# Causal masking of the transposed layer-0 attention scores moved from a PE mask matmul to an in-place GpSimd select on the probabilities

A Trainium2 kernel in raw Bass, reviewed for correctness before it was run.

## The reference

~~~python
import numpy as np
import jax
import jax.numpy as jnp
def _softmax(x, axis=-1):
    return jax.nn.softmax(x, axis=axis)
def _gelu(x):
    return jax.nn.gelu(x, approximate=True)
def _silu(x):
    return jax.nn.silu(x)
def _sigmoid(x):
    return jax.nn.sigmoid(x)
def _layernorm(x, axis=-1, eps=1e-05):
    m = jnp.mean(x, axis=axis, keepdims=True)
    v = jnp.var(x, axis=axis, keepdims=True)
    return (x - m) / jnp.sqrt(v + eps)
def _scatter_add(tgt, idx, src, axis=0):
    return tgt.at[idx].add(src)
def _segment_sum(src, seg, n):
    return jax.ops.segment_sum(src, seg, n)
kernel_name = 'mk_adaln_d2_jaxref_r8_0a7223'
def setup_inputs(seed: int=0):
    np.random.seed(seed)
    _w = jnp.asarray
    def _L0_attn_setup():
        import jax, jax.numpy as jnp
        import numpy as np
        import math
        D_MODEL = 256
        N_HEADS = 16
        HEAD_DIM = D_MODEL // N_HEADS
        key = jax.random.key(seed)
        k1, k2, k3, k4 = jax.random.split(key, 4)
        bs, seq = (2, 256)
        x = jax.random.normal(k1, (bs, seq, D_MODEL), dtype=jnp.float32)
        scale_q = 1.0 / math.sqrt(D_MODEL)
        Wq = jax.random.uniform(k2, (D_MODEL, D_MODEL), jnp.float32, -scale_q, scale_q)
        Wkv = jax.random.uniform(k3, (2 * HEAD_DIM, D_MODEL), jnp.float32, -scale_q, scale_q)
        Wo = jax.random.uniform(k4, (D_MODEL, D_MODEL), jnp.float32, -scale_q, scale_q)
        return {'x': x, 'Wq': Wq, 'Wkv': Wkv, 'Wo': Wo}
    _L0_attn_in = _L0_attn_setup()
    def _L0_ffn_setup():
        import jax, jax.numpy as jnp
        import numpy as np
        TOP_K = 8
        key = jax.random.key(seed)
        k1, k2, k3 = jax.random.split(key, 3)
        B, S, H, E = (4, 512, 256, 64)
        hidden_states = jax.random.normal(k1, (B, S, H), dtype=jnp.float32)
        router_weight = jax.random.normal(k2, (E, H), dtype=jnp.float32)
        router_bias = jnp.zeros((E,), dtype=jnp.float32)
        expert_bias = jax.random.normal(k3, (E, H), dtype=jnp.float32) * 0.1
        return {'hidden_states': hidden_states, 'router_weight': router_weight, 'router_bias': router_bias, 'expert_bias': expert_bias}
    _L0_ffn_in = _L0_ffn_setup()
    _L0_c = _w((lambda *s: np.random.randn(*s).astype(np.float32) * 0.05)(4, 256))
    _L0_wmod = _w((lambda *s: np.random.randn(*s).astype(np.float32) * 0.05)(256, 6 * 256) * 256 ** (-0.5))
    def _L1_attn_setup():
        import jax, jax.numpy as jnp
        import numpy as np
        N_HEADS = 16
        HEAD_DIM = 128
        D_MODEL = 256
        EPS = 1e-05
        def _rmsnorm(x, w):
            rms = jnp.sqrt(jnp.mean(x * x, axis=-1, keepdims=True) + EPS)
            return x / rms * w
        key = jax.random.key(seed)
        ks = jax.random.split(key, 8)
        B, T = (4, 256)
        s = D_MODEL ** (-0.5)
        return {'x': jax.random.normal(ks[0], (B, T, D_MODEL), dtype=jnp.float32), 'Wq': jax.random.normal(ks[1], (N_HEADS * HEAD_DIM, D_MODEL), dtype=jnp.float32) * s, 'Wk': jax.random.normal(ks[2], (N_HEADS * HEAD_DIM, D_MODEL), dtype=jnp.float32) * s, 'Wv': jax.random.normal(ks[3], (N_HEADS * HEAD_DIM, D_MODEL), dtype=jnp.float32) * s, 'Wo': jax.random.normal(ks[4], (D_MODEL, N_HEADS * HEAD_DIM), dtype=jnp.float32) * s, 'gq': jnp.ones((HEAD_DIM,), dtype=jnp.float32), 'gk': jnp.ones((HEAD_DIM,), dtype=jnp.float32)}
    _L1_attn_in = _L1_attn_setup()
    def _L1_ffn_setup():
        import jax, jax.numpy as jnp
        import numpy as np
        HIDDEN = 256
        INTER = 688
        LUT_SIZE = 16
        def _ghost_linear(x, idx, lut):
            w = lut[idx]
            return jnp.einsum('bsh,oh->bso', x, w)
        key = jax.random.key(seed)
        k_x, k_lut, k_g, k_u, k_d = jax.random.split(key, 5)
        x = jax.random.normal(k_x, (2, 512, HIDDEN), dtype=jnp.float32)
        lut = jax.random.normal(k_lut, (LUT_SIZE,), dtype=jnp.float32) * 0.02
        gate_idx = jax.random.randint(k_g, (INTER, HIDDEN), 0, LUT_SIZE, dtype=jnp.int32)
        up_idx = jax.random.randint(k_u, (INTER, HIDDEN), 0, LUT_SIZE, dtype=jnp.int32)
        down_idx = jax.random.randint(k_d, (HIDDEN, INTER), 0, LUT_SIZE, dtype=jnp.int32)
        return {'x': x, 'lut': lut, 'gate_idx': gate_idx, 'up_idx': up_idx, 'down_idx': down_idx}
    _L1_ffn_in = _L1_ffn_setup()
    _L1_c = _w((lambda *s: np.random.randn(*s).astype(np.float32) * 0.05)(4, 256))
    _L1_wmod = _w((lambda *s: np.random.randn(*s).astype(np.float32) * 0.05)(256, 6 * 256) * 256 ** (-0.5))
    _d = {'L0_attn_x': _L0_attn_in['x'], 'L0_attn_Wq': _L0_attn_in['Wq'], 'L0_attn_Wkv': _L0_attn_in['Wkv'], 'L0_attn_Wo': _L0_attn_in['Wo'], 'L0_ffn_router_weight': _L0_ffn_in['router_weight'], 'L0_ffn_router_bias': _L0_ffn_in['router_bias'], 'L0_ffn_expert_bias': _L0_ffn_in['expert_bias'], 'L0_c': _L0_c, 'L0_wmod': _L0_wmod, 'L1_attn_Wq': _L1_attn_in['Wq'], 'L1_attn_Wk': _L1_attn_in['Wk'], 'L1_attn_Wv': _L1_attn_in['Wv'], 'L1_attn_Wo': _L1_attn_in['Wo'], 'L1_attn_gq': _L1_attn_in['gq'], 'L1_attn_gk': _L1_attn_in['gk'], 'L1_ffn_lut': _L1_ffn_in['lut'], 'L1_ffn_gate_idx': _L1_ffn_in['gate_idx'], 'L1_ffn_up_idx': _L1_ffn_in['up_idx'], 'L1_ffn_down_idx': _L1_ffn_in['down_idx'], 'L1_c': _L1_c, 'L1_wmod': _L1_wmod}
    _x0 = _d['L0_attn_x']
    _d['L0_attn_x'] = jax.random.normal(jax.random.fold_in(jax.random.key(seed), 1), (4, 512, 256), dtype=_x0.dtype)
    del _x0
    return _d
def reference(L0_attn_x, L0_attn_Wq, L0_attn_Wkv, L0_attn_Wo, L0_ffn_router_weight, L0_ffn_router_bias, L0_ffn_expert_bias, L0_c, L0_wmod, L1_attn_Wq, L1_attn_Wk, L1_attn_Wv, L1_attn_Wo, L1_attn_gq, L1_attn_gk, L1_ffn_lut, L1_ffn_gate_idx, L1_ffn_up_idx, L1_ffn_down_idx, L1_c, L1_wmod):
    def _L0_attn_ref(x, Wq, Wkv, Wo):
        import jax, jax.numpy as jnp
        import numpy as np
        import math
        D_MODEL = 256
        N_HEADS = 16
        HEAD_DIM = D_MODEL // N_HEADS
        bs, seq, _ = x.shape
        q = x @ Wq.T
        kv = x @ Wkv.T
        k, v = jnp.split(kv, 2, axis=-1)
        q = q.reshape(bs, seq, N_HEADS, HEAD_DIM).transpose(0, 2, 1, 3)
        attn = jnp.einsum('bhqd,bkd->bhqk', q, k) / math.sqrt(HEAD_DIM)
        causal = jnp.tril(jnp.ones((seq, seq), dtype=bool))
        attn = jnp.where(causal[None, None], attn, jnp.float32(-1000000000.0))
        attn = jax.nn.softmax(attn, axis=-1)
        out = jnp.einsum('bhqk,bkd->bhqd', attn, v)
        out = out.transpose(0, 2, 1, 3).reshape(bs, seq, D_MODEL)
        return out @ Wo.T
    def _L0_ffn_ref(hidden_states, router_weight, router_bias, expert_bias):
        import jax, jax.numpy as jnp
        import numpy as np
        TOP_K = 8
        B, S, H = hidden_states.shape
        flat = hidden_states.reshape(B * S, H)
        logits = jnp.einsum('th,eh->te', flat, router_weight) + router_bias
        scores = jax.nn.softmax(logits, axis=-1)
        topk_w, topk_idx = jax.lax.top_k(scores, TOP_K)
        gathered_bias = expert_bias[topk_idx]
        out = flat * jnp.sum(topk_w, axis=-1, keepdims=True) + jnp.einsum('tk,tkh->th', topk_w, gathered_bias)
        return out.reshape(B, S, H)
    def _L1_attn_ref(x, Wq, Wk, Wv, Wo, gq, gk):
        import jax, jax.numpy as jnp
        import numpy as np
        N_HEADS = 16
        HEAD_DIM = 128
        D_MODEL = 256
        EPS = 1e-05
        def _rmsnorm(x, w):
            rms = jnp.sqrt(jnp.mean(x * x, axis=-1, keepdims=True) + EPS)
            return x / rms * w
        B, T, _ = x.shape
        H, hd = (N_HEADS, HEAD_DIM)
        q = (x @ Wq.T).reshape(B, T, H, hd)
        k = (x @ Wk.T).reshape(B, T, H, hd)
        v = (x @ Wv.T).reshape(B, T, H, hd)
        q = _rmsnorm(q, gq)
        k = _rmsnorm(k, gk)
        q = q.transpose(0, 2, 1, 3)
        k = k.transpose(0, 2, 1, 3)
        v = v.transpose(0, 2, 1, 3)
        scale = hd ** (-0.5)
        scores = jnp.einsum('bhqd,bhkd->bhqk', q, k) * scale
        q_idx = jnp.arange(T)[:, None]
        k_idx = jnp.arange(T)[None, :]
        mask = k_idx > q_idx
        scores = jnp.where(mask[None, None], -jnp.inf, scores)
        attn = jax.nn.softmax(scores.astype(jnp.float32), axis=-1).astype(q.dtype)
        out = jnp.einsum('bhqk,bhkd->bhqd', attn, v)
        out = out.transpose(0, 2, 1, 3).reshape(B, T, H * hd)
        return out @ Wo.T
    def _L1_ffn_ref(x, lut, gate_idx, up_idx, down_idx):
        import jax, jax.numpy as jnp
        import numpy as np
        HIDDEN = 256
        INTER = 688
        LUT_SIZE = 16
        def _ghost_linear(x, idx, lut):
            w = lut[idx]
            return jnp.einsum('bsh,oh->bso', x, w)
        gate = _ghost_linear(x, gate_idx, lut)
        up = _ghost_linear(x, up_idx, lut)
        h = jax.nn.silu(gate) * up
        return _ghost_linear(h, down_idx, lut)
    x = L0_attn_x
    mod = (_silu(L0_c) @ L0_wmod).reshape(L0_c.shape[0], 6, 1, -1)
    sa, ca, ga, sb, cb, gb = (mod[:, 0], mod[:, 1], mod[:, 2], mod[:, 3], mod[:, 4], mod[:, 5])
    ga = (2 * (ga >= 0) - 1) * jnp.maximum(jnp.abs(ga), 0.25)
    gb = (2 * (gb >= 0) - 1) * jnp.maximum(jnp.abs(gb), 0.25)
    h = _layernorm(x, axis=-1) * (1 + ca) + sa
    x = x + ga * _L0_attn_ref(h, L0_attn_Wq, L0_attn_Wkv, L0_attn_Wo)
    h = _layernorm(x, axis=-1) * (1 + cb) + sb
    x = x + gb * _L0_ffn_ref(h, L0_ffn_router_weight, L0_ffn_router_bias, L0_ffn_expert_bias)
    mod = (_silu(L1_c) @ L1_wmod).reshape(L1_c.shape[0], 6, 1, -1)
    sa, ca, ga, sb, cb, gb = (mod[:, 0], mod[:, 1], mod[:, 2], mod[:, 3], mod[:, 4], mod[:, 5])
    ga = (2 * (ga >= 0) - 1) * jnp.maximum(jnp.abs(ga), 0.25)
    gb = (2 * (gb >= 0) - 1) * jnp.maximum(jnp.abs(gb), 0.25)
    h = _layernorm(x, axis=-1) * (1 + ca) + sa
    x = x + ga * _L1_attn_ref(h, L1_attn_Wq, L1_attn_Wk, L1_attn_Wv, L1_attn_Wo, L1_attn_gq, L1_attn_gk)
    h = _layernorm(x, axis=-1) * (1 + cb) + sb
    x = x + gb * _L1_ffn_ref(h, L1_ffn_lut, L1_ffn_gate_idx, L1_ffn_up_idx, L1_ffn_down_idx)
    return x
_drawn_inputs = setup_inputs
def setup_inputs(seed=0):
    import zlib
    import numpy as np
    out = dict(_drawn_inputs(seed))
    spreads = {'L0_ffn_router_bias': (0.0, 2.0), 'L1_attn_gq': (1.0, 0.6), 'L1_attn_gk': (1.0, 0.6)}
    factors = {'L0_attn_Wq': 8.0,
     'L0_attn_Wkv': 4.256,
     'L0_attn_Wo': 4.024,
     'L1_ffn_lut': 5.586,
     'L0_ffn_router_weight': 2.878,
     'L0_ffn_expert_bias': 2.845}
    for name, (base, spread) in spreads.items():
        noise = np.random.default_rng([zlib.crc32(name.encode()), seed]).standard_normal(out[name].shape)
        drawn = base * np.exp(spread * noise) if base else spread * noise
        out[name] = jnp.asarray(drawn.astype(out[name].dtype))
    for name, factor in factors.items():
        out[name] = (out[name] * factor).astype(out[name].dtype)
    return out
~~~

## The kernel before

This version passed the check below.

Parts that the change does not touch are left out, as marked.

~~~python
from contextlib import ExitStack
import concourse.bass as bass
from concourse import mybir
F32 = mybir.dt.float32
F32R = mybir.dt.float32r
BF16 = mybir.dt.bfloat16
I32 = mybir.dt.int32
ALU = mybir.AluOpType
ACT = mybir.ActivationFunctionType
AX = mybir.AxisListType
P = 128
NB = 4
SEQ = 512
QT = SEQ // P
D = 256
KT = D // P
NH = 16
HD0 = 16
HD1 = 128
HG = 4
NG = NH // HG
ITEMS = HG * QT
ITEMS0 = NH * QT
NE = 64
TOPK = 8
INTER = 688
MT = -(-INTER // P)
LAST = INTER - (MT - 1) * P
LUT = 16
PIECE = INTER // 2
NMOD = 6
SA, CA, GA, SB, CB, GB = range(NMOD)
NEWTON = 3
NORM_PARTS = 5 + NEWTON
NORM_MODS = ((0, CA, SA), (0, CB, SB), (1, CA, SA), (1, CB, SB))
GA0, GB0, GA1, GB1, GC0, GS0 = range(6)
EPS = 1e-5
NEG = -1e30
Q_SLOT = (0, 0, 0, 1, 1, 2)
K_SLOT = (0, 1, 2, 0, 1, 0)
SLOTS = len(Q_SLOT)
SHIFT = SLOTS * HD0
UNITS = tuple((j, h, n) for j, n in enumerate((1, 1, 2, 4)) for h in range(0, HG, n))
GU = len(UNITS)
SLOTS0 = NG * GU
ENDS = {max(u for u in range(GU) if UNITS[u][0] == j): j for j in range(QT)}
ENDS_FIRST = min(ENDS)
NMP = 2
ROWS0 = SHIFT + NMP
TURN = 16
S_BANKS = (0, 1, 4)
VALUE = TURN + 2
PRE = SLOTS0
AFTER = SLOTS0 + VALUE + 1
CHAIN = 49
VW = 32
LAG1 = 3
SCORE_BANKS = (3, 4, 2)
class Chain:
    def __init__(self, eng, sem):
        self.eng, self.sem, self.base, self.n = eng, sem, 0, 0
    def begin(self, base):
        self.base, self.n = base, 0
    def mark(self, ins):
        self.n += 1
        ins.then_inc(self.sem, 1)
    def wait(self):
        self.eng.wait_ge(self.sem, self.base + self.n)
    def step(self, ins):
        self.mark(ins)
# ... lines 71 to 83 left out
def build(nc, a, out):
    x_v = a["x"].rearrange("b (t p) d -> p (b t) d", p=P)
    out_v = out.rearrange("b (t p) d -> p (b t) d", p=P)
    q_parts = nc.dram_tensor("q_parts", (3, D, NB * SEQ), BF16).ap()
    h1_saved = nc.dram_tensor("h1_saved", (NB, P, 2 * KT * SEQ), F32).ap()
    gates = nc.dram_tensor("gates", (6, 1, NB * D), F32).ap()
    wffn_saved = nc.dram_tensor("wffn_saved", (P, 2 * KT * INTER + MT * D), F32).ap()
    with ExitStack() as top:
        sems = {}
        def sem(name):
            if name not in sems:
                sems[name] = top.enter_context(nc.semaphore(name))
            return sems[name]
        def sb(stack, name, shape, dt=F32):
            return stack.enter_context(nc.sbuf_tensor(name, shape, dt))
        bank = [top.enter_context(nc.psum_tensor(f"bank{i}", [P, 512], F32)) for i in range(8)]
        x = sb(top, "x", [P, NB * QT, D])
        gate1 = sb(top, "gate1", [P, 2, NB, D])
        modc = sb(top, "modc", [P, 2, 4, KT, NB])
        identf = sb(top, "identf", [P, P])
        identb = sb(top, "identb", [P, P], BF16)
        maskb = sb(top, "maskb", [P, 1, P], BF16)
        maskT = sb(top, "maskT", [P, 1, P], BF16)
        pad = sb(top, "pad", [P, 96])
        hN = sb(top, "hN", [P, QT, D])
        hH = sb(top, "hH", [P, KT, SEQ], F32R)
        hL = sb(top, "hL", [P, KT, SEQ], F32R)
        hF = sb(top, "hF", [P, KT, SEQ])
        gqk = sb(top, "gqk", [P, 3])
        stats = sb(top, "stats", [P, NB * QT, 6])
        mv = sb(top, "mv", [P, NB * QT, 2])
        sm = sb(top, "sm", [P, 4, 2 * ITEMS])
        negmax = sb(top, "negmax", [P, ITEMS0])
        sums = sb(top, "sums", [P, ITEMS0])
        rsum = sb(top, "rsum", [P, ITEMS0])
        probs = sb(top, "probs", [P, 4, SEQ])
        ytmp = sb(top, "ytmp", [P, 2, D])
        lut1 = sb(top, "lut1", [P, LUT])
        s0 = ExitStack()
        wmod = sb(s0, "wmod", [P, 2, KT, NMOD * D])
# ... lines 124 to 146 left out
        WQ, WK, WV, WO, WR = (slice(o, o + n) for o, n in
# ... lines 148 to 215 left out
        class Norm:
            def __init__(self, name, which, xn, hf, small):
                self.which, self.xn, self.hf, self.small = which, xn, hf, small
                self.st, self.h, self.tp, self.hm, self.hi, self.lo = (
                    sem(f"{name}_{w}") for w in ("st", "h", "tp", "hm", "hi", "lo"))
            def dve_part(self, part, dve, ch, b, tiles=QT, at=0, carry=False):
                v, t, y, nb = (self.small[:, i, at:at + tiles] for i in range(4))
                half = lambda i: slice(i * tiles // 2, (i + 1) * tiles // 2)
# ... lines 224 to 242 left out
                else:
                    ch.wait()
                    dve.scalar_tensor_tensor(out=nb, in0=mv[:, 0:tiles, 0], scalar=-1.0, in1=y, op0=ALU.mult,
                                             op1=ALU.mult).then_inc(self.st, 1)
            def dve(self, dve, ch, b, tiles=QT, at=0):
                for part in range(NORM_PARTS):
# ... lines 249 to 283 left out
        norm_a0 = Norm("norm_a0", 0, hA, hFA, smA)
        norm_f0 = Norm("norm_f0", 1, hN, hF, sm)
        norm_a1 = Norm("norm_a1", 2, hN, hF, sm)
        norm_f1 = Norm("norm_f1", 3, hN, hF, sm)
        loaded_c, loaded_w0, loaded_x, loaded_idx, loaded_misc = map(
            sem, ("loaded_c", "loaded_w0", "loaded_x", "loaded_idx", "loaded_misc"))
        loaded_m0, loaded_m, loaded_x0, consts, q_hi, k_hi = map(
            sem, ("loaded_m0", "loaded_m", "loaded_x0", "consts", "q_hi", "k_hi"))
        silu_c, cols_pe, cols_ready, rows_pe, rows_ready, gates_saved, gates_loaded, ebg_ready = map(
            sem, ("silu_c", "cols_pe", "cols_ready", "rows_pe", "rows_ready", "gates_saved", "gates_loaded", "ebg_ready"))
        w0_hi, w0_lo = sem("w0_hi"), sem("w0_lo")
        qkv_pe, q_scaled, q_split, q_stored, k_low, k_read, v_read = map(
            sem, ("qkv_pe", "q_scaled", "q_split", "q_stored", "k_low", "k_read", "v_read"))
        dchain = [sem(f"dve_chain{i}") for i in range(6)]
        q_loaded = [sem(f"q_loaded{g}") for g in range(NG)]
        s0_pe, max0, nm_turned, nm_ready, st_pe, exp0, pv0, o_copied, o_turned, oev0 = map(
            sem, ("scores0", "max0", "negmax_turned", "negmax_ready", "scoresT0", "exp0",
                  "pv0", "o_copied", "o_turned", "o0_ready"))
        ot_pe, ot_hi, ot_lo, y0_pe = map(sem, ("oT_pe", "oT_hi", "oT_lo", "y0_pe"))
        r_pe, r_nmax, r_exp, r_w, r_tp, r_wT, r_y, r_read = map(
            sem, ("route_pe", "route_max", "route_exp", "route_w", "route_tp", "route_wT", "route_y", "route_read"))
        h1_stored = sem("h1_stored")
        gat, gat_dma = sem("gathered"), sem("gathered_dma")
        w1_loaded, w1_hi, w1_lo, h1_loaded, gqk_ready = map(
            sem, ("w1_loaded", "w1_hi", "w1_lo", "h1_loaded", "gqk_ready"))
        p1_pe, p1_act, p1_dve, qk_norm = map(
            sem, ("proj1", "proj1_copied", "proj1_stats", "qk_normed"))
        tr_pe, tr_act = sem("qkT_pe"), sem("qkT_ready")
        s1_pe, max1, exp1, nrm1, t1_pe, ev1, pv1, o1_hi, o1_lo, y1_pe, x1_add = map(
            sem, ("scores1", "max1", "exp1", "normed1", "turned1", "pT1_ready", "pv1", "o1_hi", "o1_lo",
                  "y1_pe", "x1_added"))
        rsum0, y2_gated = sem("rsum0"), sem("y2_gated")
        y1_gated, rsum1 = sem("y1_gated"), sem("rsum1")
        f_loaded, f_zero, f_hi, f_lo = map(sem, ("f_loaded", "f_zero", "f_hi", "f_lo"))
        gu_pe, f_silu, f_h, f_hhi, f_hlo, y2_pe, x2_add, stored = map(
            sem, ("gateup_pe", "silu", "f_h", "f_h_hi", "f_h_lo", "y2_pe", "x2_added", "stored"))
# ... lines 320 to 327 left out
        def _(sp):
# ... lines 329 to 332 left out
            for name, cols in (("wq0", WQ), ("wk0", WK), ("wv0", WV), ("wo0", WO), ("wr", WR)):
                sp.dma_start(w0[:, :, cols], a[name].rearrange("(k p) n -> p k n", p=P)).then_inc(loaded_w0, 16)
            sp.dma_start(kmask[:, :], a["kmask"]).then_inc(loaded_misc, 16)
            sp.dma_start(wmod[:, 0, :, 2 * D:], wm[0][:, :, 2 * D:]).then_inc(loaded_m, 16)
            sp.dma_start(wmod[:, 1, :, :], wm[1]).then_inc(loaded_m, 16)
            sp.dma_start(x[:, QT:, :], x_v[:, QT:, :]).then_inc(loaded_x, 16)
            sp.dma_start(gqk[:, 0:2], a["gqk"]).then_inc(gqk_ready, 16)
            sp.dma_start(ebias[:, :], a["ebias"]).then_inc(loaded_misc, 16)
            sp.dma_start(rbias[:, :], a["rbias"].to_broadcast([P, NE])).then_inc(loaded_misc, 16)
            def store_q(b):
                for m in range(KT):
# ... lines 344 to 347 left out
            def load_q(b, g):
                sp.wait_ge(q_stored, (b + 1) * KT * 3 * 16)
                if b:
                    sp.wait_ge(st_pe, (b - 1) * SLOTS0 + (g + 1) * GU)
                for s, part in enumerate(Q_SLOT):
                    sp.dma_start(qst[s * HD0:(s + 1) * HD0, g * HG * SEQ:(g + 1) * HG * SEQ].rearrange("d (h t) -> d h t", h=HG),
                                 q_parts[part].rearrange("(h d) t -> d h t", d=HD0)[:, g * HG:(g + 1) * HG, b * SEQ:(b + 1) * SEQ]
                                 ).then_inc(q_loaded[g], 16)
            def load_negmax(b, g):
                sp.wait_ge(nm_turned, b * NG + g + 1)
                rows = qst[SHIFT:ROWS0, g * HG * SEQ:(g + 1) * HG * SEQ].rearrange("p (i j q) -> p i j q", j=QT, q=VW)
                for j in range(QT):
                    sp.dma_start(rows[:, :, j, :], nmt[j * VW:(j + 1) * VW, :]).then_inc(nm_ready, 16)
            store_q(0)
            for g in range(NG):
# ... lines 363 to 382 left out
            def load_h1(b):
                sp.dma_start(f32(hH[:, :, :]).rearrange("p k t -> p (k t)"), h1_saved[b, :, 0:KT * SEQ]).then_inc(h1_loaded, 16)
                sp.dma_start(f32(hL[:, :, :]).rearrange("p k t -> p (k t)"), h1_saved[b, :, KT * SEQ:]).then_inc(h1_loaded, 16)
            sp.wait_ge(st_pe, NB * SLOTS0)
            load_w1(0)
            sp.wait_ge(r_pe, NB)
# ... lines 389 to 401 left out
            load_later_h1(NG - 1)
            with sp.Fori(0, NB) as b:
                for t2 in range(2):
                    sp.wait_ge(x2_add, b * 2 + t2 + 1)
                    sp.dma_start(out_v[:, bass.ds(b * QT + 2 * t2, 2), :], xb(b, 2 * t2, 2)).then_inc(stored, 16)
            sp.wait_ge(stored, NB * 2 * 16)
        @block.gpsimd
        def _(pool):
            pool.memset(identf[:, :], 0.0).then_inc(consts, 1)
            pool.memset(ones[:, :], 0.0).then_inc(consts, 1)
            pool.wait_ge(consts, 2)
            pool.affine_select(out=identf[:, :], in_=identf[:, :], compare_op=ALU.not_equal, fill=1.0, base=0,
                               pattern=[[-1, P]], channel_multiplier=1).then_inc(consts, 1)
            pool.affine_select(out=maskb[:, 0, :], in_=ones[:, :], compare_op=ALU.is_ge, fill=NEG, base=0,
                               pattern=[[-1, P]], channel_multiplier=1).then_inc(consts, 1)
            pool.affine_select(out=maskT[:, 0, :], in_=ones[:, :], compare_op=ALU.is_ge, fill=NEG, base=0,
                               pattern=[[1, P]], channel_multiplier=-1).then_inc(consts, 1)
            pool.memset(sc[:, :, :, :], 0.0).then_inc(consts, 1)
            pool.wait_ge(consts, 6)
            pool.tensor_copy(identb[:, :], identf[:, :]).then_inc(consts, 1)
            pool.memset(vS[:, :, :], 1.0).then_inc(consts, 1)
            pool.wait_ge(rows_ready, 3)
            for kind in range(4):
                pool.dma_start(gates[kind].rearrange("one (b d) -> (one b) d", b=NB),
                               grows[kind * VW:kind * VW + NB, :]).then_inc(gates_saved, 16)
            for i, kind in enumerate((GC0, GS0)):
                pool.dma_start(gates[kind].rearrange("one (b d) -> (one b) d", b=NB),
                               gffn[VW:VW + NB, i * D:(i + 1) * D]).then_inc(gates_saved, 16)
            pool.wait_ge(gates_saved, 6 * 16)
            pool.dma_start(gb64[:, :, :].rearrange("p b d -> p (b d)"),
                           gates[GB0].to_broadcast([NE, NB * D])).then_inc(gates_loaded, 16)
            pool.dma_start(ebg[NE:NE + 1, :, :].rearrange("p b d -> p (b d)"), gates[GS0]).then_inc(gates_loaded, 16)
            for tile, i, kind in ((gate0, 0, GA0), (gate0, 1, GC0), (gate1, 0, GA1), (gate1, 1, GB1)):
                pool.dma_start(tile[:, i, :, :].rearrange("p b d -> p (b d)"),
                               gates[kind].to_broadcast([P, NB * D])).then_inc(gates_loaded, 16)
            pool.wait_ge(gates_loaded, 6 * 16)
            pool.wait_ge(loaded_misc, 48)
            pool.tensor_tensor(ebg[0:NE, :, :], ebias[:, :].rearrange("p (one d) -> p one d", one=1).to_broadcast([NE, NB, D]),
                               gb64[:, :, :], ALU.mult).then_inc(ebg_ready, 1)
            n = [0]
            def link(ins):
                n[0] += 1
                ins.then_inc(gat, 1)
                pool.wait_ge(gat, n[0])
            pool.dma_start(lut1[:, :], a["lut"].to_broadcast([P, LUT])).then_inc(loaded_idx, 16)
            jobs = [(a[f"idx_{w}"][k * P:(k + 1) * P, o:o + PIECE], P, PIECE, n * KT * INTER + k * INTER + o)
                    for n, w in enumerate(("gate", "up")) for k in range(KT) for o in range(0, INTER, PIECE)]
            jobs += [(a["idx_down"][m * P:min((m + 1) * P, INTER), :], min(P, INTER - m * P), D, 2 * KT * INTER + m * D)
                     for m in range(MT)]
            pool.wait_ge(norm_a1.lo, NB * KT)
            pool.wait_ge(h1_stored, NB * 32)
            for i, (src, rows, cols, at) in enumerate(jobs):
                part, acc, tmp = gidx[0:rows, 0:cols], gacc[0:rows, 0:cols], gtmp[0:rows, 0:cols]
                pool.dma_start(part, src).then_inc(loaded_idx, 16)
# ... lines 456 to 475 left out
            for i, (at, hi, lo) in enumerate(strips):
                cols = INTER if i < 2 * KT else MT * D // 2
                raw = wraw[:, 0:cols]
                if i >= 2 * KT:
                    raw = raw.rearrange("p (m n) -> p m n", n=D)
                if i:
                    pool.wait_ge(f_lo, i)
                pool.dma_start(wraw[:, 0:cols], wffn_saved[:, at:at + cols]).then_inc(f_loaded, 16)
                pool.wait_ge(f_loaded, (i + 1) * 16)
                pool.tensor_copy(hi, raw).then_inc(f_hi, 1)
                pool.wait_ge(f_hi, i + 1)
                pool.tensor_tensor(lo, raw, f32(hi), ALU.subtract).then_inc(f_lo, 1)
        @block.scalar
        def _(act):
            act.wait_ge(loaded_c, 16)
            act.wait_ge(consts, 8)
            act.activation(sc[:, :, :, 0:NB], cT[:, :, :, :], ACT.Silu).then_inc(silu_c, 1)
            def copy_cols(first, last):
                for kind in range(2):
                    act.activation(modc[:, kind, first:last, :, :], cols[:, kind, first:last, :, :], ACT.Copy,
                                   bias=1.0 - kind).then_inc(cols_ready, 1)
            def pre0(n, b):
                if n == 2:
                    if b:
                        norm_a0.wait_ready(act, b - 1)
                    else:
                        act.wait_ge(cols_ready, 2)
                    norm_a0.act_mod(act, b)
                elif n == 3:
                    act.wait_ge(qkv_pe, b * (KT + 2))
                    norm_a0.act_high(act, b, hH2)
# ... lines 507 to 536 left out
            def after0(n, b):
# ... lines 538 to 561 left out
                elif n == 33:
                    act.wait_ge(r_tp, b + 1)
                    act.activation(wT[:, :], bank[7][0:NE + 1, :], ACT.Copy).then_inc(r_wT, 1)
                elif n == 34 and last:
                    split_w1(0, 3 * KT, 3 * KT + HG)
# ... lines 567 to 590 left out
            for s in range((NB - 1) * SLOTS0 + AFTER + CHAIN):
                for i, b in at(s, TURN, SLOTS0):
                    g, (k, h, heads) = i // GU, UNITS[i % GU]
                    w = SEQ - k * P
                    act.wait_ge(st_pe, b * SLOTS0 + i + 1)
                    if h == 0 and b * NG + g > 0:
                        act.wait_ge(pv0, (b * NG + g - 1) * QT + k + 1)
                    act.activation(pT0[k][:, h:h + heads, 0:w],
                                   bank[2 + i % 2][:, 0:heads * w].rearrange("p (h q) -> p h q", h=heads),
                                   ACT.Exp).then_inc(exp0, 1)
                for i, b in at(s, VALUE + 1, SLOTS0):
                    if i % GU == GU - 1:
                        g = i // GU
                        act.wait_ge(pv0, (b * NG + g + 1) * QT)
                        act.wait_ge(o_turned, b * NG + g)
                        act.activation(oRaw[:, :], bank[5][:, :], ACT.Copy).then_inc(o_copied, 1)
                for n, b in at(s, -PRE, PRE):
                    if b:
# ... lines 609 to 657 left out
            def swiglu(b, following):
                for m in range(MT):
# ... lines 660 to 664 left out
                    act.activation(hmH[:, m, :], hf[:, m % 2, :], ACT.Copy).then_inc(f_hhi, 1)
                    if m == 4 and following is not None:
                        norm_f1.act_scale(act, following, following + 1)
                if following is not None:
                    norm_f1.wait_ready(act, b)
                    norm_f1.act_mod(act, following)
                    act.wait_ge(gu_pe, following * MT)
                    norm_f1.act_high(act, following, hH)
            norm_f1.act_scale(act, 0, 1)
            norm_f1.act_mod(act, 0)
            act.wait_ge(p1_pe, NG * NB * 3 * QT)
            norm_f1.act_high(act, 0, hH)
            act.wait_ge(y1_pe, NG * NB * 2)
            for b in range(NB):
                swiglu(b, b + 1 if b + 1 < NB else None)
        @block.vector
        def _(dve):
            chains = [Chain(dve, s) for s in dchain]
            dve.wait_ge(consts, 8)
            ch = chains[0]
            dve.wait_ge(loaded_x0, 16)
            norm_a0.dve(dve, ch, 0)
            dve.wait_ge(w0_hi, 1)
            dve.tensor_tensor(w0L[:, :, :], w0[:, :, :], f32(w0H[:, :, :]), ALU.subtract).then_inc(w0_lo, 1)
            ch_pre, ch_nm, ch_after = chains[1], chains[4], chains[2]
            def pre0(n, b):
                ch = ch_pre
                if n == 4:
                    dve.wait_ge(qkv_pe, b * (KT + 2))
                    norm_a0.dve_low(dve, b, hH2, hL2)
                elif n in (14, 15):
                    m = n - 14
                    dve.wait_ge(q_hi, b * KT + m + 1)
                    ch.step(dve.tensor_tensor(q32[:, m, :], q32[:, m, :], qhi[:, m, :], ALU.subtract))
# ... lines 699 to 705 left out
                elif n == 17:
                    dve.wait_ge(k_low, b + 1)
                    if b == 0:
                        dve.wait_ge(loaded_misc, 48)
                    ch.step(dve.tensor_copy(kmi[:, :], klo[:, :]))
                    ch.step(dve.tensor_tensor(klo[:, :], klo[:, :], kmi[:, :], ALU.subtract))
                elif n == 18:
# ... lines 713 to 715 left out
                    dve.scalar_tensor_tensor(out=kst[:, b * SEQ:(b + 1) * SEQ], in0=khi[:, :], scalar=kmask[:, 0:1],
                                             in1=klo[:, :], op0=ALU.mult, op1=ALU.add).then_inc(k_read, 1)
            for n in range(PRE):
                pre0(n, 0)
# ... lines 720 to 726 left out
            dve.scalar_tensor_tensor(out=grows[:, :], in0=gmag[:, :], scalar=0.25, in1=gsign[:, :], op0=ALU.max,
                                     op1=ALU.mult).then_inc(rows_ready, 1)
            dve.wait_ge(rows_ready, 1)
            gb = grows[VW:2 * VW, :]
            dve.scalar_tensor_tensor(out=gffn[VW:2 * VW, 0:D], in0=bank[3][VW:2 * VW, D:2 * D], scalar=1.0, in1=gb,
                                     op0=ALU.add, op1=ALU.mult).then_inc(rows_ready, 1)
            dve.tensor_tensor(gffn[VW:2 * VW, D:2 * D], bank[3][VW:2 * VW, 0:D], gb, ALU.mult).then_inc(rows_ready, 1)
            def after0(n, b):
                ch = ch_after
# ... lines 736 to 740 left out
                elif n in (8, 9):
                    t2 = n - 8
                    dve.wait_ge(gates_loaded, 6 * 16)
                    dve.wait_ge(y0_pe, b * 2 + t2 + 1)
                    ch.step(dve.tensor_tensor(ytmp[:, :, :], bank[6 + t2][:, :].rearrange("p (t d) -> p t d", d=D),
# ... lines 746 to 755 left out
                elif n == 24:
                    dve.wait_ge(r_pe, b + 1)
                    ch.step(dve.tensor_tensor(lg[:, :, :], bank[6][:, 0:QT * NE].rearrange("p (t e) -> p t e", e=NE),
                                              rbias[:, :].rearrange("p (one e) -> p one e", one=1).to_broadcast([P, QT, NE]), ALU.add))
                    dve.tensor_reduce(rsm[:, 0, :], lg[:, :, :], AX.X, ALU.max, negate=True).then_inc(r_nmax, 1)
                elif n == 27:
                    dve.wait_ge(r_exp, (b + 1) * QT)
# ... lines 763 to 770 left out
                elif n == 29:
# ... lines 772 to 774 left out
                    dve.tensor_tensor(ex[:, :, :], ex[:, :, :], rsm[:, 2, :].rearrange("p (t one) -> p t one", one=1).to_broadcast([P, QT, NE + 1]),
                                      ALU.mult).then_inc(r_w, 1)
                elif n == 30 and last:
                    split_w1(0, slice(0, 3 * KT))
# ... lines 779 to 805 left out
            for s in range((NB - 1) * SLOTS0 + AFTER + CHAIN):
                for i, b in at(s, 0, SLOTS0):
# ... lines 808 to 810 left out
                    to = g * ITEMS + h * QT + t
                    dve.wait_ge(s0_pe, b * SLOTS0 + i + 1)
                    dve.tensor_reduce(negmax[:, to:to + (heads - 1) * QT + 1:QT],
                                      bank[S_BANKS[(b * SLOTS0 + i) % 3]][:, 0:heads * w].rearrange("p (h k) -> p h k", h=heads),
                                      AX.X, ALU.max, negate=True).then_inc(max0, 1)
                for i, b in at(s, GU, SLOTS0):
                    if i % GU == 0:
                        g = i // GU
                        nm = negmax[:, g * ITEMS:(g + 1) * ITEMS]
                        dve.wait_ge(max0, b * SLOTS0 + (g + 1) * GU)
                        ch_nm.step(dve.tensor_copy(nmp[:, 0, :], nm))
                        ch_nm.step(dve.tensor_tensor(nmp[:, 1, :], nm, nmp[:, 0, :], ALU.subtract))
                        if b * NG + g:
                            dve.wait_ge(nm_ready, (b * NG + g) * QT * 16)
                        dve.transpose(nmt[:, :], nmp[:, :, :].rearrange("p j i -> p (j i)")).then_inc(nm_turned, 1)
                for i, b in at(s, VALUE + 2, SLOTS0):
                    if i % GU == GU - 1:
                        g = i // GU
                        dve.wait_ge(o_turned, b * NG + g + 1)
                        pv = bank[5][:, :].rearrange("p (t h d) -> p t h d", t=QT, d=VW)
                        dve.reciprocal(rsum0_t[:, :, :, :], pv[:, :, :, HD0:HD0 + 1]).then_inc(rsum0, 1)
# ... lines 832 to 834 left out
                        dve.tensor_tensor(
                            oTok[:, :, g * HG * HD0:(g + 1) * HG * HD0].rearrange("p t (h d) -> p t h d", d=HD0),
                            pv[:, :, :, 0:HD0], rsum0_t[:, :, :, :].to_broadcast([P, QT, HG, HD0]),
                            ALU.mult).then_inc(oev0, 1)
                for n, b in at(s, -PRE, PRE):
                    if b:
# ... lines 841 to 844 left out
            def add_y1(it, b):
                for t2 in range(2):
                    dve.wait_ge(y1_pe, it * 2 + t2 + 1)
                    dve.tensor_tensor(ytmp[:, :, :], bank[5 + t2][:, :].rearrange("p (t d) -> p t d", d=D),
                                      gate(gate1, 0, b).to_broadcast([P, 2, D]), ALU.mult).then_inc(y1_gated, 1)
                    dve.wait_ge(y1_gated, it * 2 + t2 + 1)
                    dve.tensor_tensor(xb(b, 2 * t2, 2), xb(b, 2 * t2, 2), ytmp[:, :, :], ALU.add).then_inc(x1_add, 1)
                    dve.wait_ge(x1_add, it * 2 + t2 + 1)
            def round1(it, before):
# ... lines 854 to 873 left out
                for u in range(2 * QT):
                    rows = qk[:, u // 2, u % 2, :].rearrange("p (h d) -> p h d", d=HD1)
                    r = sm[:, 2, u * HG:(u + 1) * HG].rearrange("p (h one) -> p h one", one=1)
                    dve.tensor_tensor(rows, rows, r.to_broadcast([P, HG, HD1]), ALU.mult).then_inc(qk_norm, 1)
                if before is not None:
                    add_y1(it - 1, before)
                for s in range(ITEMS + LAG1 + 4):
                    i = s - 2
                    if 0 <= i < ITEMS:
                        n = (i % QT + 1) * P
                        dve.wait_ge(rsum1, it * ITEMS + i + 1)
                        dve.tensor_scalar(probs[:, i % 4, 0:n], probs[:, i % 4, 0:n], rsum[:, i:i + 1], None,
                                          ALU.mult).then_inc(nrm1, 1)
                    if s < ITEMS:
                        i, n = s, (s % QT + 1) * P
                        dve.wait_ge(s1_pe, it * ITEMS + i + 1)
                        dve.tensor_reduce(negmax[:, i:i + 1], bank[SCORE_BANKS[i % 3]][:, 0:n], AX.X, ALU.max,
                                          negate=True).then_inc(max1, 1)
                    i = s - 1
                    if 0 <= i < ITEMS:
# ... lines 894 to 914 left out
            def swiglu(b, following):
                for m in range(MT):
                    dve.wait_ge(f_silu, b * MT + m + 1)
                    dve.wait_ge(f_hlo, b * MT + max(m - 1, 0))
                    dve.tensor_tensor(hf[:, m % 2, :], bank[2 * (m % 2) + 1][:, :], sg[:, m % 2, :], ALU.mult).then_inc(f_h, 1)
                    if following is not None:
                        for part in range(NORM_PARTS)[m * 2:(m + 1) * 2]:
# ... lines 922 to 926 left out
                for t2 in range(2):
                    dve.wait_ge(y2_pe, b * 2 + t2 + 1)
                    dve.tensor_tensor(ytmp[:, :, :], bank[4 + t2][:, :].rearrange("p (t d) -> p t d", d=D),
                                      gate(gate1, 1, b).to_broadcast([P, 2, D]), ALU.mult).then_inc(y2_gated, 1)
                    dve.wait_ge(y2_gated, b * 2 + t2 + 1)
                    dve.tensor_tensor(xb(b, 2 * t2, 2), xb(b, 2 * t2, 2), ytmp[:, :, :], ALU.add).then_inc(x2_add, 1)
                    dve.wait_ge(x2_add, b * 2 + t2 + 1)
            norm_f1.dve(dve, ch, 0)
            norm_f1.dve_low(dve, 0, hH, hL)
            for b in range(NB):
                swiglu(b, b + 1 if b + 1 < NB else None)
        @block.tensor
        def _(pe):
            def columns(first, last):
                for kind in range(2):
                    for i in range(first, last):
                        l, *cs = NORM_MODS[i]
                        c = cs[kind]
                        for m in range(KT):
                            for k in range(KT):
                                mm = pe.matmul(cols[:, kind, i, m, :], wmod[:, l, k, c * D + m * P:c * D + (m + 1) * P],
                                               sc[:, l, k, 0:NB], start=(k == 0), stop=(k == KT - 1))
                mm.then_inc(cols_pe, 1)
            pe.wait_ge(consts, 8)
            pe.wait_ge(silu_c, 1)
            pe.wait_ge(loaded_m0, 16)
            columns(0, 1)
            def pre0(n, b):
                if n == 1:
                    if b:
                        pe.wait_ge(k_low, b)
                        pe.wait_ge(v_read, b)
                    if b >= 3:
                        pe.wait_ge(r_nmax, b - 2)
                    norm_a0.pe(pe, b)
                elif n in (12, 13):
                    m = n - 12
                    norm_a0.wait_ready(pe, b)
                    if b >= 3:
# ... lines 966 to 998 left out
            def after0(n, b):
                if n == 2:
                    pe.wait_ge(oev0, (b + 1) * NG)
                    if b + 2 < NB:
                        pe.wait_ge(k_low, b + 3)
# ... lines 1004 to 1036 left out
                elif n == 35:
                    pe.wait_ge(r_wT, b + 1)
                    if b == 0:
                        pe.wait_ge(gates_loaded, 6 * 16)
                        pe.wait_ge(ebg_ready, 1)
                    for t in range(QT):
                        last = pe.matmul(bank[6 + t // 2][:, (t % 2) * D:(t % 2 + 1) * D], wT[:, t * P:(t + 1) * P], ebg[:, b, :],
# ... lines 1044 to 1046 left out
                    if b + 3 < NB:
                        pe.wait_ge(k_low, b + 4)
                        pe.wait_ge(v_read, b + 4)
                    norm_a1.pe(pe, b)
            for s in range((NB - 1) * SLOTS0 + AFTER + CHAIN):
                for i, b in at(s, TURN, SLOTS0):
                    g, (k, h, heads) = i // GU, UNITS[i % GU]
                    w = SEQ - k * P
                    if i % GU == 0:
                        pe.wait_ge(nm_ready, (b * NG + g + 1) * QT * 16)
                    if b == i == 0:
                        pe.wait_ge(rows_ready, 3)
                    pe.wait_ge(exp0, max(b * SLOTS0 + i - 1, 0))
                    to = bank[2 + i % 2][:, 0:heads * w].rearrange("p (h q) -> p h q", h=heads)
                    qs = qst[0:ROWS0, (g * HG + h) * SEQ:(g * HG + h + heads) * SEQ].rearrange("p (h q) -> p h q", h=heads)
                    pe.matmul(to, kst[0:ROWS0, b * SEQ + k * P:b * SEQ + (k + 1) * P], qs[:, :, k * P:], start=True, stop=False)
                    pe.matmul(to[:, :, 0:P], identb[:, :], maskT[:, :, :].to_broadcast([P, heads, P]), start=False,
                              stop=True).then_inc(st_pe, 1)
                for i, b in at(s, 0, SLOTS0):
                    g, (j, h, heads) = i // GU, UNITS[i % GU]
                    t = QT - 1 - j
                    w = (t + 1) * P
                    if i == 0:
                        pe.wait_ge(k_read, b + 1)
                    if i % GU == 0:
                        pe.wait_ge(q_loaded[g], (b + 1) * SLOTS * 16)
                    if b == 0 and i == 2:
                        pe.wait_ge(cols_ready, 4)
                    pe.wait_ge(max0, max(b * SLOTS0 + i - 2, 0))
                    to = bank[S_BANKS[(b * SLOTS0 + i) % 3]][:, 0:heads * w].rearrange("p (h k) -> p h k", h=heads)
                    for c in range(heads):
                        q = (g * HG + h + c) * SEQ + t * P
                        pe.matmul(to[:, c, :], qst[0:SHIFT, q:q + P], kst[0:SHIFT, b * SEQ:b * SEQ + w],
                                  start=(c == 0), stop=False)
                    pe.matmul(to[:, :, t * P:], identb[:, :], maskb[:, :, :].to_broadcast([P, heads, P]), start=False,
                              stop=True).then_inc(s0_pe, 1)
                for i, b in at(s, VALUE, SLOTS0):
                    if i % GU in ENDS:
                        g, k = i // GU, ENDS[i % GU]
                        if k == 0:
                            pe.wait_ge(oev0, b * NG + g)
                        if i == ENDS_FIRST:
                            pe.wait_ge(v_read, b + 1)
                        pe.wait_ge(exp0, b * SLOTS0 + i + 1)
                        for h in range(HG):
                            last = pe.matmul(bank[5][h * VW:(h + 1) * VW, k * P:], vS[:, b * QT + k, :], pT0[k][:, h, :],
                                             start=(k == 0), stop=(k == QT - 1))
                        last.then_inc(pv0, 1)
                for i, b in at(s, VALUE + 2, SLOTS0):
                    if i % GU == GU - 1:
                        pe.wait_ge(o_copied, b * NG + i // GU + 1)
                        for t in range(QT):
                            last = pe.transpose(bank[5][:, t * P:(t + 1) * P], oRaw[:, t * P:(t + 1) * P], identf[:, :])
                        last.then_inc(o_turned, 1)
                for n, b in at(s, -PRE, PRE):
                    if b:
                        pre0(n, b)
                for n, b in at(s, AFTER, CHAIN):
                    after0(n, b)
# ... lines 1106 to 1115 left out
            def round1(g, it, first):
# ... lines 1117 to 1142 left out
                for s in range(ITEMS + LAG1 + 1):
                    if s < ITEMS:
# ... lines 1145 to 1150 left out
                        pe.matmul(bank[SCORE_BANKS[i % 3]][:, t * P:n], identb[:, :], maskb[:, 0, :], start=False,
                                  stop=True).then_inc(s1_pe, 1)
                    i = s - LAG1
                    if 0 <= i < ITEMS:
# ... lines 1155 to 1205 left out
RSQRT_STEPS = 2 + 3 * NEWTON
N1_STEPS = 5 + 1 + RSQRT_STEPS
def kernel(**inputs):
# ... lines 1209 to 1218 left out
    arrays = {
# ... lines 1220 to 1224 left out
        "wk0": np.tile(wk.T, (1, P // HD0)),
# ... lines 1226 to 1241 left out
    aps = {k: nc.dram_tensor(f"in_{k}", v.shape, mybir.dt.from_np(v.dtype), kind="ExternalInput").ap()
           for k, v in arrays.items()}
    out = nc.dram_tensor("out", (NB, SEQ, D), F32, kind="ExternalOutput").ap()
# ... lines 1245 to 1248 left out
~~~

## The change

The transposed scores of layer 0 no longer receive a mask through a second accumulating matmul. ScalarE exponentiates the raw block, and GpSimd then zeroes the entries of each diagonal 128×128 block whose key lies after the query. A new semaphore, `causal0`, hands the block to the value matmul, and the value stage moves one slot later to leave room for the extra hop. This takes one PE matmul and one constant tile out of the busiest loop.

~~~diff
--- before.py
+++ after.py
@@ -48,9 +48,9 @@
 NMP = 2
 ROWS0 = SHIFT + NMP
 TURN = 16
 S_BANKS = (0, 1, 4)
-VALUE = TURN + 2
+VALUE = TURN + 3
 PRE = SLOTS0
 AFTER = SLOTS0 + VALUE + 1
 CHAIN = 49
 VW = 32
@@ -102,9 +102,8 @@
         modc = sb(top, "modc", [P, 2, 4, KT, NB])
         identf = sb(top, "identf", [P, P])
         identb = sb(top, "identb", [P, P], BF16)
         maskb = sb(top, "maskb", [P, 1, P], BF16)
-        maskT = sb(top, "maskT", [P, 1, P], BF16)
         pad = sb(top, "pad", [P, 96])
         hN = sb(top, "hN", [P, QT, D])
         hH = sb(top, "hH", [P, KT, SEQ], F32R)
         hL = sb(top, "hL", [P, KT, SEQ], F32R)
@@ -295,10 +294,10 @@
         qkv_pe, q_scaled, q_split, q_stored, k_low, k_read, v_read = map(
             sem, ("qkv_pe", "q_scaled", "q_split", "q_stored", "k_low", "k_read", "v_read"))
         dchain = [sem(f"dve_chain{i}") for i in range(6)]
         q_loaded = [sem(f"q_loaded{g}") for g in range(NG)]
-        s0_pe, max0, nm_turned, nm_ready, st_pe, exp0, pv0, o_copied, o_turned, oev0 = map(
-            sem, ("scores0", "max0", "negmax_turned", "negmax_ready", "scoresT0", "exp0",
+        s0_pe, max0, nm_turned, nm_ready, st_pe, exp0, causal0, pv0, o_copied, o_turned, oev0 = map(
+            sem, ("scores0", "max0", "negmax_turned", "negmax_ready", "scoresT0", "exp0", "causal0",
                   "pv0", "o_copied", "o_turned", "o0_ready"))
         ot_pe, ot_hi, ot_lo, y0_pe = map(sem, ("oT_pe", "oT_hi", "oT_lo", "y0_pe"))
         r_pe, r_nmax, r_exp, r_w, r_tp, r_wT, r_y, r_read = map(
             sem, ("route_pe", "route_max", "route_exp", "route_w", "route_tp", "route_wT", "route_y", "route_read"))
@@ -413,12 +412,10 @@
             pool.affine_select(out=identf[:, :], in_=identf[:, :], compare_op=ALU.not_equal, fill=1.0, base=0,
                                pattern=[[-1, P]], channel_multiplier=1).then_inc(consts, 1)
             pool.affine_select(out=maskb[:, 0, :], in_=ones[:, :], compare_op=ALU.is_ge, fill=NEG, base=0,
                                pattern=[[-1, P]], channel_multiplier=1).then_inc(consts, 1)
-            pool.affine_select(out=maskT[:, 0, :], in_=ones[:, :], compare_op=ALU.is_ge, fill=NEG, base=0,
-                               pattern=[[1, P]], channel_multiplier=-1).then_inc(consts, 1)
             pool.memset(sc[:, :, :, :], 0.0).then_inc(consts, 1)
-            pool.wait_ge(consts, 6)
+            pool.wait_ge(consts, 5)
             pool.tensor_copy(identb[:, :], identf[:, :]).then_inc(consts, 1)
             pool.memset(vS[:, :, :], 1.0).then_inc(consts, 1)
             pool.wait_ge(rows_ready, 3)
             for kind in range(4):
@@ -433,12 +430,20 @@
             pool.dma_start(ebg[NE:NE + 1, :, :].rearrange("p b d -> p (b d)"), gates[GS0]).then_inc(gates_loaded, 16)
             for tile, i, kind in ((gate0, 0, GA0), (gate0, 1, GC0), (gate1, 0, GA1), (gate1, 1, GB1)):
                 pool.dma_start(tile[:, i, :, :].rearrange("p b d -> p (b d)"),
                                gates[kind].to_broadcast([P, NB * D])).then_inc(gates_loaded, 16)
-            pool.wait_ge(gates_loaded, 6 * 16)
-            pool.wait_ge(loaded_misc, 48)
-            pool.tensor_tensor(ebg[0:NE, :, :], ebias[:, :].rearrange("p (one d) -> p one d", one=1).to_broadcast([NE, NB, D]),
-                               gb64[:, :, :], ALU.mult).then_inc(ebg_ready, 1)
+            for b in range(NB):
+                for i in range(SLOTS0):
+                    k, h, heads = UNITS[i % GU]
+                    own = pT0[k][:, h:h + heads, 0:P]
+                    pool.wait_ge(exp0, b * SLOTS0 + i + 1)
+                    pool.affine_select(out=own, in_=own, compare_op=ALU.is_ge, fill=0.0, base=0,
+                                       pattern=[[0, heads], [1, P]], channel_multiplier=-1).then_inc(causal0, 1)
+                    if b == 0 and i == GU - 1:
+                        pool.wait_ge(gates_loaded, 6 * 16)
+                        pool.wait_ge(loaded_misc, 48)
+                        pool.tensor_tensor(ebg[0:NE, :, :], ebias[:, :].rearrange("p (one d) -> p one d", one=1).to_broadcast([NE, NB, D]),
+                                           gb64[:, :, :], ALU.mult).then_inc(ebg_ready, 1)
             n = [0]
             def link(ins):
                 n[0] += 1
                 ins.then_inc(gat, 1)
@@ -487,9 +492,9 @@
                 pool.tensor_tensor(lo, raw, f32(hi), ALU.subtract).then_inc(f_lo, 1)
         @block.scalar
         def _(act):
             act.wait_ge(loaded_c, 16)
-            act.wait_ge(consts, 8)
+            act.wait_ge(consts, 7)
             act.activation(sc[:, :, :, 0:NB], cT[:, :, :, :], ACT.Silu).then_inc(silu_c, 1)
             def copy_cols(first, last):
                 for kind in range(2):
                     act.activation(modc[:, kind, first:last, :, :], cols[:, kind, first:last, :, :], ACT.Copy,
@@ -679,9 +684,9 @@
                 swiglu(b, b + 1 if b + 1 < NB else None)
         @block.vector
         def _(dve):
             chains = [Chain(dve, s) for s in dchain]
-            dve.wait_ge(consts, 8)
+            dve.wait_ge(consts, 7)
             ch = chains[0]
             dve.wait_ge(loaded_x0, 16)
             norm_a0.dve(dve, ch, 0)
             dve.wait_ge(w0_hi, 1)
@@ -946,9 +951,9 @@
                             for k in range(KT):
                                 mm = pe.matmul(cols[:, kind, i, m, :], wmod[:, l, k, c * D + m * P:c * D + (m + 1) * P],
                                                sc[:, l, k, 0:NB], start=(k == 0), stop=(k == KT - 1))
                 mm.then_inc(cols_pe, 1)
-            pe.wait_ge(consts, 8)
+            pe.wait_ge(consts, 7)
             pe.wait_ge(silu_c, 1)
             pe.wait_ge(loaded_m0, 16)
             columns(0, 1)
             def pre0(n, b):
@@ -1058,10 +1063,9 @@
                         pe.wait_ge(rows_ready, 3)
                     pe.wait_ge(exp0, max(b * SLOTS0 + i - 1, 0))
                     to = bank[2 + i % 2][:, 0:heads * w].rearrange("p (h q) -> p h q", h=heads)
                     qs = qst[0:ROWS0, (g * HG + h) * SEQ:(g * HG + h + heads) * SEQ].rearrange("p (h q) -> p h q", h=heads)
-                    pe.matmul(to, kst[0:ROWS0, b * SEQ + k * P:b * SEQ + (k + 1) * P], qs[:, :, k * P:], start=True, stop=False)
-                    pe.matmul(to[:, :, 0:P], identb[:, :], maskT[:, :, :].to_broadcast([P, heads, P]), start=False,
+                    pe.matmul(to, kst[0:ROWS0, b * SEQ + k * P:b * SEQ + (k + 1) * P], qs[:, :, k * P:], start=True,
                               stop=True).then_inc(st_pe, 1)
                 for i, b in at(s, 0, SLOTS0):
                     g, (j, h, heads) = i // GU, UNITS[i % GU]
                     t = QT - 1 - j
@@ -1086,9 +1090,9 @@
                         if k == 0:
                             pe.wait_ge(oev0, b * NG + g)
                         if i == ENDS_FIRST:
                             pe.wait_ge(v_read, b + 1)
-                        pe.wait_ge(exp0, b * SLOTS0 + i + 1)
+                        pe.wait_ge(causal0, b * SLOTS0 + i + 1)
                         for h in range(HG):
                             last = pe.matmul(bank[5][h * VW:(h + 1) * VW, k * P:], vS[:, b * QT + k, :], pT0[k][:, h, :],
                                              start=(k == 0), stop=(k == QT - 1))
                         last.then_inc(pv0, 1)
~~~

## The check

The check is the build for the chip, then a run in the instruction-level simulator with its race detector on. The run must end, and the outputs must be finite and agree with the reference within bounds. The ways it can end:

A. it passes
B. a data race: two accesses to the same memory (SBUF, PSUM or DRAM) that nothing orders, a PSUM bank conflict among them
C. a semaphore race: a wait that different increments can meet, or an increment or clear that is not ordered with a wait and can change what the wait sees
D. deadlock or hang: instructions wait on each other for ever, whether the build finds the cycle, the simulator stops, or the run times out
E. NaN or inf turns up in an output or on the way
F. wrong values: finite, but they differ from the reference by more than the check allows
G. a read of memory that was never written or still holds another tile's data, or an access out of bounds
H. the build refuses the kernel: no space, an operand or instruction that the hardware rules do not allow, or a check of the builder such as low-precision accumulation
I. the chip stops the program with an error

## The review, before the run

**pT0 ownership.** ScalarE writes `pT0[k][:, h:h + heads, 0:w]` and bumps `exp0`. GpSimd waits `exp0, b * SLOTS0 + i + 1`, rewrites columns `0:P` of the same heads, and bumps `causal0`. PE waits `causal0, b * SLOTS0 + i + 1` at the last unit of each key tile. `GU` is 11 and the ends are 3, 7, 9 and 10, so that count covers every head of the tile. GpSimd waited on each `exp0` first, so the columns it leaves alone are ordered for PE too. ScalarE's next overwrite waits on `pv0`, which follows PE's wait on `causal0`, so GpSimd's write is closed as well. Units still being written use other heads or tiles.

**Counts.** GpSimd runs 4 × 44 selects in the order in which ScalarE produces units. `consts` now ends at 7 (two memsets, two selects, `sc`, `identb`, `vS`). The inner wait is 5, and the three visible waits on 8 became 7. `st_pe` still rises once per unit, now from a single matmul with `start=True, stop=True`, which is a complete group in its bank.

**Mask.** The partition is the key and the free index is the query. `pattern=[[0, heads], [1, P]], channel_multiplier=-1` with `is_ge` keeps q ≥ k, the condition `maskT` had. Later columns of the tile are all allowed. The denominator comes from the ones column of `vS` after the select, so it also excludes masked keys.

**Numerics.** `negmax` is still the causal maximum, so masked entries reach `Exp` with positive arguments. Scores have a standard deviation near 4.62 · 2.46 · 4 / 4 ≈ 11.4. Only the first rows of tile 0 have a weak maximum; there the excess is typically 30 and in extreme rows about 70. Overflow needs about 88.7, which is a chance of a few percent over the 64 first rows. The select replaces the value rather than multiplying it, so even an infinity would not reach the output.

**GpSimd order.** It enters the loop after `rows_ready` and the gate DMAs, all produced before the main loop. `ebg` is computed after unit 10, and PE needs it only at chain step 35, slot 99. The later gather starts after `norm_a1.lo`. GpSimd touches only SBUF here, which matters because the Trainium skill's PSUM page bars it from PSUM.

**Slot shift.** `VALUE` is 19 and `AFTER` is 64, so `after0(n, b)` shares a slot with `pre0(n - 24, b + 3)`; it was n − 25.
- ScalarE's `pv0` waits: the next group's unit at k=0 runs at slot 11g+27 and its PV at 11g+22. The other tiles have at least as much slack.
- Bank 5: `oev0` at 11g+31 precedes the next PV at 11g+33, the same distance as before.
- `r_nmax` at chain step 24 now falls in slot 0 of the next period. PE asks for it in `pre0(1)`, so DVE is still ahead.
- PE's waits on `k_low` and `v_read` inside `after0` now come later, which is safer.

**Least trusted place.** This is `elif n in (12, 13)` in PE's `pre0`, under `if b >= 3`, whose wait is not shown. Banks 6 and 7 hold the routing output written at chain step 35, now slot 11, so the wait is probably for DVE's read of it. A read at steps 36 and 37 lands in slots 12 and 13, which still works if each bank is counted separately. PE issues its slot-12 scores before `pre0`, so DVE can reach its `after0`. A read at step 37 for the first bank, or a wait for both banks at slot 12, would hang: DVE would need slot-13 scores from a blocked PE. The placement at 12 and 13 suggests one slot of slack, which this change just consumes.

**Layout.** Removing `maskT` moves later tiles by 256 bytes, stage 0 and stage 1 alike, so their overlaps should not change. All visible uses of `maskT` are gone.

A 69, B 4, C 1, D 15, E 4, F 3, G 1, H 3, I 0

Forecast: A

## The result

The version produced NaN or inf.

~~~text
NonfiniteError: dt.float32@bank2_set:[[512, 128], [1, 512]]_acted has 11 nonfinite elements, 0.01678466796875%
~~~

## Why

**The fault.** The old version added the causal mask to the transposed scores before the exponential. A second matmul, `pe.matmul(to[:, :, 0:P], identb[:, :], maskT[:, :, :].to_broadcast([P, heads, P]), start=False,`, put `NEG = -1e30` on every masked entry, so `Exp` gave 0 there. The change drops that matmul and ends the group at the first one. It masks only afterwards, with GpSimd's `affine_select` on `pT0`.

The shift inside the exponent still comes from the causal maximum. The untransposed scores keep their `maskb` matmul, and `negmax` is reduced from them. For an allowed pair the exponent is therefore at most about 0. For a masked pair nothing bounds it.

Take query 0 of a head. Its only allowed key is key 0, so the shift is s(0,0). ScalarE now evaluates exp(s(0,k) − s(0,0)) for all 127 later keys of the block. With scores of standard deviation near 11, a low s(0,0) and a long q vector can carry that difference past 88.72, where fp32 `exp` overflows. Query 1 has two allowed keys, query 2 three, and so on, so the first few rows are all exposed.

**The message.** It names bank 2 as 128 rows by 512 columns, with the suffix `_acted`. That is 65,536 elements, and 11 of them are 0.01678 %. The activation from `bank[2 + i % 2][:, 0:heads * w]` has 512 columns for k = 0 (one head of 512), k = 2 (two of 256) and k = 3 (four of 128). Tile k = 0 is by far the likeliest, since a query of tile 2 already takes its maximum over at least 257 keys.

The suffix, the bank and the width fit the `Exp` result, so the run most likely stops there, before the later select can overwrite those entries.

**Repair.** None is shown. The smallest one the evidence supports is to mask before `Exp` again: restore `maskT`, its `affine_select`, the `consts` counts of 6 and 8, and the accumulating matmul, with `stop=False` on the first matmul and `stop=True` and the `st_pe` increment on the second. This is not run in the new version, but the version before the change had those lines and passed. It cures the overflow, because every exponent is then at most about 0. The select, `causal0` and the later `VALUE` become redundant and can go too, provided that PE's value stage waits on `exp0` again.

Dropping the `maskb` matmul of layer 0, so that the maximum covers masked keys, is not a safe substitute (not run). In a row whose excess passes 88, the allowed terms shrink below fp32's normal range and the row sum may be zero.

The `consts` counts, the move of the `ebg` product, the `causal0` waits and the shift of `VALUE` have no part in this failure.

**Not settled.** The message names no instruction, unit or query, and does not say inf or NaN. Other code uses bank 2 as well. Eleven nonfinite elements in one block are probably more than one borderline row would give, and the text does not tell whether one query or several produced them. Whether anything else would fail after this point is also unknown.

## On a chip

The overflow probably does little harm to the output: only masked entries can overflow, all of them lie in columns `0:P`, and the select is written to replace them with 0 before the value matmul reads them. The Trainium skill's page "ScalarE: Activation LUTs" says that exp overflows far on the positive side, but nothing shown runs `affine_select` over an infinity, so this rests on reading the code.

## The review in hindsight

The review found the exact spot: "masked entries reach `Exp` with positive arguments". Two steps then let it go.

The first was "Overflow needs about 88.7, which is a chance of a few percent over the 64 first rows." That took a typical spread and a guessed tail for what is an unbounded quantity. It counted only query 0, although queries 1, 2 and 3 also have maxima over very few keys. Its text also gives one spread for all rows and does not let it vary with the length of q from row to row and head to head. The run shows 11 nonfinite elements in one block.

The second was "even an infinity would not reach the output." That may hold, but it answers a narrower question: an infinity on the way is a failure too, and `Exp` writes it before GpSimd can touch it.

The code showed the hazard without statistics. `negmax` comes from scores that include `maskb`, the removed matmul was the only thing that held masked exponents down, and no clamp stands between the PSUM scores and `ACT.Exp`. The bound "exponent at most 0" had been lost, and that should have put E ahead of A. A long paragraph of the review went to a possible hang in the pre-stage, which this run neither confirmed nor refuted.

## What to carry to other kernels

When a mask moves from before an exponential to after it, check that the subtracted maximum still covers every entry that is exponentiated, the masked ones included. If it covers only the allowed entries, it does not bound the masked exponents, and the first rows of the sequence, with one or a few allowed keys, are where overflow is likeliest. A maximum that does cover the masked entries needs a check of its own: where a masked score lies far above the allowed ones, the allowed terms can underflow and the row sum may be zero. A later select that would discard the infinity does not help against a checker that looks at the result of the `Exp` activation itself.
